# A change to a kernel

A Trainium2 kernel in raw Bass. Each change is traced through the code before it is run; then its result is given, and at the end why.

## The inputs

From the reference program:

~~~python
kernel_name = 'mk_macaron_d2_jaxref_r8_58c84e'
~~~

The reference program's inputs, by name, type and shape:

~~~text
L0_attn_x: float32 [32, 256, 128]
L0_attn_W_qkv: float32 [384, 128]
L0_attn_b_qkv: float32 [384]
L0_ffn_router_w: float32 [128, 8]
L0_ffn_w1: float32 [8, 128, 512]
L0_ffn_b1: float32 [8, 512]
L0_ffn_w2: float32 [8, 512, 128]
L0_ffn_b2: float32 [8, 128]
L0_ffn_gamma: float32 [8, 128]
L0_ffn_beta: float32 [8, 128]
L1_attn_w_q: float32 [128, 1024]
L1_attn_w_k: float32 [128, 1024]
L1_attn_w_v: float32 [128, 1024]
L1_attn_w_o: float32 [1024, 128]
L1_attn_rel_bias_table: float32 [32, 16]
L1_ffn_w_gate: float32 [352, 128]
L1_ffn_w_up: float32 [352, 128]
L1_ffn_w_down: float32 [128, 352]
~~~

## The kernel

This version passes the check below. Parts that the changes do not touch are left out, as marked.

~~~python
from contextlib import ExitStack
import numpy as np
import concourse.bass as bass
import concourse.mybir as mybir
F32 = mybir.dt.float32
F16 = mybir.dt.float16
I32 = mybir.dt.int32
U32 = mybir.dt.uint32
ALU = mybir.AluOpType
ACT = mybir.ActivationFunctionType
AX = mybir.AxisListType
P = 128
D = 128
SEQ = 256
BATCH = 32
TOKENS = BATCH * SEQ
TILES = TOKENS // P
GT = 4
GROUPS = TILES // GT
GN = GT * P
SEQ_TILES = SEQ // P
# ... lines 22 to 50 left out
        self.eng, self.sem, self.n = eng, sem, 0
# ... lines 52 to 54 left out
    def link(self, ins):
        self.n += 1
        ins.then_inc(self.sem, 1)
        self.eng.wait_ge(self.sem, self.n)
def rsqrt_guess(v, chain, y, var, t):
    chain.link(v.tensor_scalar(t.bitcast(I32), var.bitcast(I32), 1, None, ALU.logical_shift_right))
    chain.link(v.tensor_scalar(y.bitcast(I32), t.bitcast(I32), -1.0, RSQRT_MAGIC, ALU.mult, ALU.add))
def newton_step(v, chain, y, var, t):
    chain.link(v.scalar_tensor_tensor(t, y, 1.0, y, ALU.mult, ALU.mult))
    chain.link(v.scalar_tensor_tensor(t, t, -0.5, var, ALU.mult, ALU.mult))
    chain.link(v.scalar_tensor_tensor(y, t, 1.5, y, ALU.add, ALU.mult))
def rsqrt(v, chain, y, var, t):
    rsqrt_guess(v, chain, y, var, t)
    for _ in range(NEWTON_STEPS):
        newton_step(v, chain, y, var, t)
class LayerNorm:
    def __init__(self, mem, rows, eps):
        self.rows, self.eps = rows, eps
        self.stats = mem.sb("ln_stats", [P, rows, 6])
        self.mv = mem.sb("ln_mean_var", [P, rows, 2])
        self.var = mem.sb("ln_var", [P, rows])
        self.tmp = mem.sb("ln_tmp", [P, rows])
        self.rstd = mem.sb("ln_rstd", [P, rows])
    PARTS = 2 + NEWTON_STEPS
    def statistics(self, v, chain, x, first_part=0):
        for part in range(first_part, self.PARTS):
            self.statistics_part(v, chain, x, part)
    def statistics_part(self, v, chain, x, part):
        if part == 0:
            for r in range(self.rows):
                ins = v.bn_stats(self.stats[:, r, :], x(r))
            chain.link(ins)
        elif part == 1:
            for r in range(self.rows):
                ins = v.bn_aggr(self.mv[:, r, :], self.stats[:, r, :])
            chain.link(ins)
            chain.link(v.tensor_scalar(self.var[:], self.mv[:, :, 1], self.eps, None, ALU.add))
# ... lines 92 to 97 stand in the diff
            v.bn_stats(self.stats[:, t, :].rearrange("p t s -> p (t s)"), x_res[:, t, :].rearrange("p t d -> p (t d)"))
    def normalise(self, v, z, x):
        for r in range(self.rows):
            ins = v.tensor_scalar(z(r), x(r), self.mv[:, r, 0:1], self.rstd[:, r:r + 1], ALU.subtract, ALU.mult)
        return ins
def loop_groups(eng, first, last, body):
    if last > first:
        with eng.Fori(first, last) as i:
            body(i)
def there(i, n):
    return not isinstance(i, int) or 0 <= i + n < GROUPS
def loop_and_peel(eng, before, behind, body):
    for i in range(before):
        body(i)
    loop_groups(eng, before, GROUPS - behind, body)
    for i in range(GROUPS - behind, GROUPS):
        body(i)
def decay_attention(nc, name, x_res, ident, wqkv_dram, bqk_dram, bv_dram, decay_dram, combine):
    with ExitStack() as stack:
# ... lines 117 to 127 left out
        ln = LayerNorm(m, GT, 1e-5)
        shift = m.sb("shift", [P, GT])
        if combine:
            combine.allocate(m, GROUPS)
# ... lines 132 to 138 left out
        link = m.sem("link")
        stats_ready, z_ready = m.sem("stats_ready"), m.sem("z_ready")
# ... lines 141 to 157 left out
        def _(v):
            chain = Chain(v, link)
            def statistics(i):
                if combine:
                    combine.add(v, i)
                ln.statistics_part(v, chain, lambda r: x_res[:, i * GT + r, :], 0)
                if there(i, -1):
                    v.wait_ge(z_ready, i)
                ln.statistics(v, chain, None, first_part=1)
                v.scalar_tensor_tensor(shift[:], ln.mv[:, :, 0], -1.0, ln.rstd[:], ALU.mult, ALU.mult).then_inc(stats_ready, 1)
            def values(i):
                v.wait_ge(v_done, i + 1)
                v.tensor_tensor(val[:], v_ps[:], bv[:].unsqueeze(1).to_broadcast([P, GT, D]), ALU.add).then_inc(v_ready, 1)
            def body(i):
# ... lines 172 to 175 left out
                if there(i, 3):
                    statistics(i + 3)
                v.wait_ge(o_done, i + 1)
                xg = x_res[:, bass.ds(i * GT, GT), :]
                v.tensor_tensor(xg, o_ps[:], xg, ALU.add).then_inc(o_free, 1)
# ... lines 181 to 184 left out
            for i in range(3):
                statistics(i)
# ... lines 187 to 190 left out
        def _(act):
            def normalise(i):
                act.wait_ge(stats_ready, i + 1)
                if there(i, -1):
                    act.wait_ge(z_turned, i)
                for r in range(GT):
                    ins = act.activation(z[:, r:r + 1, :], x_res[:, bass.ds(i * GT + r, 1), :], ACT.Identity,
                                         bias=shift[:, r:r + 1], scale=ln.rstd[:, r:r + 1])
# ... lines 199 to 280 left out
EXPERTS = 8
# ... lines 282 to 287 left out
BLOCK_ROWS = BLOCK_TILES * P
REGION = TOKENS + BLOCK_ROWS
ROW = D + 1
STEP = 8
STEPS = TILES // STEP
SET = 2
SET_TILES = SET * BLOCK_TILES
# ... lines 295 to 322 left out
def route_tokens(nc, name, x_res, ident, a, w, dram_rows, scattered, stream):
    with ExitStack() as stack:
# ... lines 325 to 331 left out
        before = m.sb("before", [P, P], F16)
        ones = m.sb("ones", [P, P], F16)
        zeros = m.sb("zeros", [P, SPARE_TILES, ROW])
        slots_f32 = m.sb("slots_f32", [P, TILES * TOP_K + SPARE_TILES])
        slots = m.sb("slots", [P, TILES * TOP_K + SPARE_TILES], U32)
# ... lines 337 to 342 left out
        spread = m.sb("spread", [P, TILES])
        tanh = m.sb("tanh", [P, TILES])
        hot = m.sb("hot", [P, TILES, TOP_K, EXPERTS])
# ... lines 346 to 349 left out
        row = m.sb("row", [P, TILES, TOP_K])
        target = [m.sb(f"target{b}", [P, STEP, TOP_K], U32) for b in range(2)]
        tail = m.sb("tail", [1, EXPERTS], I32)
        ln = LayerNorm(m, STEP, 1e-5)
        shift = m.sb("shift", [P, STEP])
        count = m.sb("count", [P, EXPERTS])
        count_int = m.sb("count_int", [P, EXPERTS], I32)
        blocks = m.sb("blocks", [P, EXPERTS])
# ... lines 358 to 362 left out
        slot_of = slots[:, 0:TILES * TOP_K].rearrange("p (t k) -> p t k", k=TOP_K)
# ... lines 364 to 367 left out
        loaded, link = m.sem("loaded"), m.sem("link")
        stats_ready, z_ready, z_turned, zT_ready = m.sem("stats_ready"), m.sem("z_ready"), m.sem("z_turned"), m.sem("zT_ready")
# ... lines 370 to 377 left out
        def step_pairs(eng, pair, behind_first=None):
# ... lines 379 to 383 left out
        def behind(j, s, n):
            return not isinstance(j, int) or 0 <= 2 * j + s + n < STEPS
        @block.sync
        def _(sp):
# ... lines 388 to 406 left out
            for e in range(EXPERTS):
                at = sp.value_load(tail[0:1, e:e + 1], min_val=0, max_val=EXPERTS * REGION - BLOCK_ROWS)
                sp.dma_start(dram_rows[bass.ds(at, BLOCK_ROWS), :].rearrange("(t p) d -> p t d", p=P),
# ... lines 410 to 414 left out
        def _(v):
            chain = Chain(v, link)
            def statistics(i, first):
                if stream and isinstance(i, int) and i % 2 == 0 and i // 2 < STREAM_PARTS:
                    stream.wait_part(v, i // 2)
                ln.statistics_part(v, chain, lambda r: x_res[:, i * STEP + r, :], 0)
                if not first:
                    v.wait_ge(z_ready, i)
                ln.statistics(v, chain, None, first_part=1)
                v.scalar_tensor_tensor(shift[:], ln.mv[:, :, 0], -1.0, ln.rstd[:], ALU.mult, ALU.mult).then_inc(stats_ready, 1)
            def choose(j, s):
# ... lines 426 to 441 left out
                v.tensor_tensor(both[:], hot[:, tiles, 0, :], hot[:, tiles, 1, :], ALU.add).then_inc(both_ready, 1)
                v.wait_ge(counted, i + 1)
                chain.link(v.tensor_tensor(free[:], f_ps[:], taken[:].unsqueeze(1).to_broadcast([P, STEP, EXPERTS]), ALU.add))
                v.tensor_tensor(taken[:], taken[:], n_ps[:], ALU.add)
# ... lines 446 to 448 left out
                chain.link(v.tensor_reduce(row[:, tiles, :], picked[:], AX.X, ALU.add))
                if behind(j, s, -2):
                    v.wait_ge(scattered[s], j * SCATTERS)
                v.tensor_scalar(target[s][:], row[:, tiles, :], 0.0, None, ALU.add)
                v.tensor_copy(z[s][:, :, :, D:ROW].bitcast(U32), slot_of[:, tiles, :].unsqueeze(3)).then_inc(target_ready, 1)
            def pair(j):
                chain.restart()
                if stream and not isinstance(j, int):
                    for n in range(STREAM_PARTS):
                        stream.wait_part(v, n)
                for s in range(2):
                    if behind(j, s, 1):
                        statistics(j * 2 + s + 1, False)
# ... lines 462 to 467 left out
            def tables():
                chain.link(v.tensor_tensor(count[:], taken[:], region_start[:], ALU.subtract))
                chain.link(v.tensor_scalar(count_int[:], count[:], float(BLOCK_ROWS - 1), None, ALU.add))
                chain.link(v.tensor_scalar(count_int[:], count_int[:], BLOCK_ROWS.bit_length() - 1, None, ALU.logical_shift_right))
                chain.link(v.tensor_copy(blocks[:], count_int[:]))
                for e in range(EXPERTS):
                    chain.link(v.tensor_tensor(first_block[:, e + 1:e + 2], first_block[:, e:e + 1], blocks[:, e:e + 1], ALU.add))
                v.memset(offset[:, EXPERTS:EXPERTS + 1], float(EMPTY_START - (BLOCKS - EMPTY_BLOCKS) * BLOCK_ROWS))
                chain.link(v.scalar_tensor_tensor(offset[:, 0:EXPERTS], first_block[:, 0:EXPERTS], -float(BLOCK_ROWS), region_start[:],
                                                  ALU.mult, ALU.add))
# ... lines 478 to 481 left out
                chain.link(v.tensor_reduce(of_block[:, 0, :], reached[:], AX.X, ALU.add))
                chain.link(v.tensor_scalar(w["expert_of"][:, EXPERTS_AHEAD:], of_block[:, 0, :], -1.0, float(EXPERTS - 1), ALU.add, ALU.min))
                chain.link(v.tensor_tensor(reached[:], reached[:], rise[0:1, :].unsqueeze(1).to_broadcast([1, BLOCKS, EXPERTS + 1]),
                                           ALU.mult))
                chain.link(v.tensor_reduce(of_block[:, 1, :], reached[:], AX.X, ALU.add))
                chain.link(v.scalar_tensor_tensor(w["row_of"][:], block_ids[:], float(BLOCK_ROWS), of_block[:, 1, :], ALU.mult, ALU.add))
# ... lines 488 to 490 left out
            statistics(0, True)
# ... lines 492 to 494 left out
            v.tensor_copy(zeros[:, :, D:ROW].bitcast(U32), slots[:, TILES * TOP_K:TILES * TOP_K + SPARE_TILES].unsqueeze(2))
# ... lines 496 to 501 left out
            v.tensor_scalar(w["gate"][:, 0, :], tanh[:], -0.25, 0.25, ALU.mult, ALU.add)
            chain.link(v.tensor_scalar(w["gate"][:, 1, :], tanh[:], 0.25, 0.25, ALU.mult, ALU.add))
        @block.scalar
        def _(act):
            def normalise(j, s):
                i = j * 2 + s
                act.wait_ge(stats_ready, i + 1)
                if behind(j, s, -2):
                    act.wait_ge(scattered[s], j * SCATTERS)
                for r in range(STEP):
                    ins = act.activation(z[s][:, r:r + 1, 0, 0:D], x_res[:, bass.ds(i * STEP + r, 1), :], ACT.Identity,
                                         bias=shift[:, r:r + 1], scale=ln.rstd[:, r:r + 1])
# ... lines 514 to 526 left out
            def keep_high_w1():
                act.wait_ge(weights_loaded, 16 * 5)
                for e in range(EXPERTS):
                    if e > 0:
                        act.wait_ge(w1_ready, 2 * e)
                    act.activation(w["w1_high"][:, e, :, :], w1[:, e, :, :], ACT.Copy, scale=W1_SCALE).then_inc(w1_ready, 1)
            step_pairs(act, pair, keep_high_w1)
            act.wait_ge(spread_ready, STEPS)
            act.activation(tanh[:], spread[:], ACT.Tanh, scale=0.5).then_inc(tanh_ready, 1)
# ... lines 536 to 583 left out
def run_experts(nc, name, ident, w, dram_rows, dram_results, returned):
    with ExitStack() as stack:
# ... lines 586 to 597 left out
        ln = LayerNorm(m, 2 * SET_TILES, 1e-6)
# ... lines 599 to 601 left out
        link, z_turned, high_ready, low_ready = m.sem("link"), m.sem("z_turned"), m.sem("high_ready"), m.sem("low_ready")
# ... lines 603 to 613 left out
        def set_rings(eng, ring, unrolled=1):
# ... lines 615 to 618 left out
        def behind(j, q, n):
            return not isinstance(j, int) or 0 <= RING * j + q + n < SETS
        def early(n, first):
            return isinstance(n, int) and n < first
        def load_values(table, kind, highest):
            _, values = nc.values_load_multi_w_load_instructions(
                table, engines=[kind], min_val=0, max_val=highest,
                skip_runtime_bounds_check_because="counted up from zero in whole blocks and clamped where the table is made")
# ... lines 627 to 632 left out
        def tiles(b):
            return slice(b * BLOCK_TILES, (b + 1) * BLOCK_TILES)
        @block.sync
        def _(sp):
            def load_rows(n, q):
                starts = load_values(w["row_of"][0:1, bass.ds(n * SET, SET)], mybir.EngineType.SP,
                                     EMPTY_START + EMPTY_BLOCKS * BLOCK_ROWS - BLOCK_ROWS)
                for b, at in enumerate(starts):
                    sp.dma_start(z[q][:, tiles(b), :], dram_rows[bass.ds(at, BLOCK_ROWS), :].rearrange("(t p) d -> p t d", p=P))\
# ... lines 642 to 724 left out
        def _(act):
            def keep_high(n, b, s):
# ... lines 727 to 729 left out
                act.activation(zT_high[s][:, b, :], t_ps[b][:], ACT.Copy, scale=EXPERT_Z_SCALE).then_inc(high_ready, 1)
            def hidden(n, b, e):
                for half in range(HALVES):
                    act.wait_ge(h_done, (n * SET + b) * HALVES + (half + 1))
                    for c in range(half * 2, half * 2 + 2):
                        ins = act.activation(hT[:, b, c, :], h_ps[half][:, c % 2, :], ACT.Gelu, scale=1.0 / (EXPERT_Z_SCALE * W1_SCALE),
# ... lines 736 to 746 left out
            def there_is(j, n):
                return not isinstance(j, int) or 2 * j + n < SETS
# ... lines 749 to 759 left out
        def _(v):
# ... lines 761 to 765 left out
            def residual(n, q):
# ... lines 767 to 769 left out
                v.tensor_tensor(res[s][:], o_ps[s][:], z_b2[q][:], ALU.add).then_inc(o_free, 1)
                v.wait_ge(o_free, n + 1)
                for r in range(SET_TILES):
                    ins = v.bn_stats(ln.stats[:, s * SET_TILES + r, :], res[s][:, r, :])
                chain.link(ins)
                for r in range(SET_TILES):
                    ins = v.bn_aggr(ln.mv[:, s * SET_TILES + r, :], ln.stats[:, s * SET_TILES + r, :])
                chain.link(ins)
            def roots(first, last):
                at = slice(first * SET_TILES, last * SET_TILES)
                chain.link(v.tensor_scalar(ln.var[:, at], ln.mv[:, at, 1], ln.eps, None, ALU.add))
                rsqrt(v, chain, ln.rstd[:, at], ln.var[:, at], ln.tmp[:, at])
            def normalise(n, nth, q):
                s = q % 2
                v.wait_ge(affine_loaded[q], nth * SET_LOADS + SET_LOADS)
                for r in range(SET_TILES):
                    at = s * SET_TILES + r
                    ins = v.scalar_tensor_tensor(scaled[s][:, r, :], res[s][:, r, :], ln.mv[:, at, 0:1],
# ... lines 788 to 791 left out
                for r in range(SET_TILES):
                    at = s * SET_TILES + r
                    ins = v.scalar_tensor_tensor(result[s][:, r, :], scaled[s][:, r, :], ln.rstd[:, at:at + 1],
                                                 affine[q][:, r // BLOCK_TILES, BETA, :], ALU.mult, ALU.add)
                ins.then_inc(result_ready, 1)
            def ring(j):
                chain.restart()
                for q in range(RING):
# ... lines 800 to 804 left out
                    if behind(j, q, -2):
                        if q % 2 == 0:
                            roots(0, 2)
# ... lines 808 to 814 left out
            roots(0, 1)
            normalise(SETS - 2, SETS // RING - 1, RING - 2)
            residual(SETS - 1, RING - 1)
            roots(1, 2)
            normalise(SETS - 1, SETS // RING - 1, RING - 1)
        @block.gpsimd
        def _(pool):
            def add_b2(n, nth, q):
# ... lines 823 to 830 left out
                pool.tensor_tensor(z_b2[q][:].rearrange("p (b t) d -> p b t d", b=SET),
                                   z[q][:, :, 0:D].rearrange("p (b t) d -> p b t d", b=SET),
                                   b2[q][:].unsqueeze(2).to_broadcast(shape), ALU.add).then_inc(zb_ready, 1)
# ... lines 834 to 862 left out
class Combine:
# ... lines 864 to 874 left out
    def load(self, sp, i, first):
        for h in range(self.HALVES):
            if not (isinstance(i, int) and i == 0):
# ... lines 878 to 887 left out
    def load_all(self, sp):
        self.load(sp, 0, 0)
        loop_groups(sp, 1, self.groups, lambda i: self.load(sp, i, 0))
        loop_groups(sp, self.groups, GROUPS, lambda i: self.load(sp, i, self.groups))
    def weigh_second(self, act, i, first=0):
        for r in range(GT):
# ... lines 894 to 897 left out
            ins = act.activation(got, got, ACT.Copy, scale=self.gate[:, 1, t])
        ins.then_inc(self.weighted, 1)
    def add_first(self, v, i, first=0):
        for r in range(GT):
# ... lines 902 to 906 left out
            ins = v.scalar_tensor_tensor(x, got, self.gate[:, 0, t], x, ALU.mult, ALU.add)
        ins.then_inc(self.added_one, 1)
    def add_second(self, eng, i, first=0):
# ... lines 910 to 914 left out
        eng.tensor_tensor(xg, xg, second, ALU.add).then_inc(self.added, 1)
    def add(self, v, i, first=0):
# ... lines 917 to 921 left out
INNER = 352
INNER_CHUNKS = [(c, min(P, INNER - c)) for c in range(0, INNER, P)]
CHUNK_COUNT = len(INNER_CHUNKS)
PAD = CHUNK_COUNT * P - INNER
# ... lines 926 to 932 left out
class Fp4:
    def __init__(self, mem, name, width):
        self.width, self.blocks = width, width // FP4_BLOCK
        self.peak = mem.sb(name + "_peak", [P, self.blocks])
        self.scale = mem.sb(name + "_scale", [P, self.blocks])
        self.inverse = mem.sb(name + "_inverse", [P, self.blocks])
        self.ratio = mem.sb(name + "_ratio", [P, width])
        self.power = mem.sb(name + "_power", [P, width])
        self.steps = mem.sb(name + "_steps", [P, width])
    def blocked(self, ap):
        return ap.rearrange("p (n b) -> p n b", b=FP4_BLOCK)
    def per_block(self, ap):
        return ap.unsqueeze(2).to_broadcast([P, self.blocks, FP4_BLOCK])
    def peaks(self, v, src):
        return v.tensor_reduce(self.peak[:], self.blocked(src), AX.X, ALU.max, apply_absolute_value=True)
    def scales_of_peaks(self, v, chain):
        chain.link(v.tensor_scalar(self.scale[:], self.peak[:], 1.0 / FP4_MAX, 1e-12, ALU.mult, ALU.max))
        chain.link(v.reciprocal(self.inverse[:], self.scale[:]))
# ... lines 951 to 954 left out
    def divide(self, eng, src):
        return eng.tensor_tensor(self.blocked(self.ratio[:]), self.blocked(src), self.per_block(self.inverse[:]), ALU.mult)
# ... lines 957 to 959 left out
    def round_up(self, eng):
        return eng.tensor_tensor(self.steps[:], self.ratio[:], self.power[:], ALU.add)
    def round_back(self, eng):
        return eng.tensor_tensor(self.steps[:], self.steps[:], self.power[:], ALU.subtract)
# ... lines 964 to 967 left out
    def rescale(self, eng, out):
        return eng.tensor_tensor(self.blocked(out), self.blocked(self.steps[:]), self.per_block(self.scale[:]), ALU.mult)
class Fp4Stream:
    def __init__(self, mem, name, width, peak):
        self.width, self.blocks, self.peak = width, width // FP4_BLOCK, peak
        self.raised = mem.sb(name + "_raised", [P, self.blocks])
        self.scale = mem.sb(name + "_scale", [P, self.blocks])
        self.inverse = mem.sb(name + "_inverse", [P, self.blocks])
        self.ratio = mem.sb(name + "_ratio", [P, width])
        self.steps = mem.sb(name + "_steps", [P, width])
    def blocked(self, ap):
        return ap.rearrange("p (n b) -> p n b", b=FP4_BLOCK)
    def per_block(self, ap, blocks):
        return ap.unsqueeze(2).to_broadcast([P, blocks, FP4_BLOCK])
    def peaks(self, v, src):
        return v.tensor_reduce(self.peak, self.blocked(src), AX.X, ALU.max, apply_absolute_value=True)
    def raised_scales(self, v, floor):
        return v.scalar_tensor_tensor(self.raised[:], self.peak, 1.0 / FP4_MAX / JUST_UNDER_1,
                                      floor[:].to_broadcast([P, self.blocks]), ALU.mult, ALU.max)
    def scales(self, v, floor):
        return v.scalar_tensor_tensor(self.scale[:], self.peak, 1.0 / FP4_MAX, floor[:].to_broadcast([P, self.blocks]),
                                      ALU.mult, ALU.max)
    def invert(self, v):
        return v.reciprocal(self.inverse[:], self.raised[:])
    def divide(self, eng, src, part=0, parts=1):
        at, size, blocks = self.width // parts * part, self.width // parts, self.blocks // parts
        inverse = self.inverse[:, part * blocks:(part + 1) * blocks]
        return eng.tensor_tensor(self.blocked(self.ratio[:, at:at + size]), self.blocked(src[:, at:at + size]),
                                 self.per_block(inverse, blocks), ALU.mult)
    def size(self, act, sized, part=0, parts=1):
        at, size = self.width // parts * part, self.width // parts
        return act.activation(sized, self.ratio[:, at:at + size], ACT.Abs, scale=STEP_SCALE)
    def round_up(self, v, sized, part=0, parts=1):
        at, size = self.width // parts * part, self.width // parts
        return v.scalar_tensor_tensor(self.steps[:, at:at + size], sized, ROUND, self.ratio[:, at:at + size], ALU.max, ALU.add)
    def round_back(self, v, sized, part=0, parts=1):
# ... lines 1004 to 1011 stand in the diff
    def __init__(self, m, w_up_gate, w_down, ident, a):
        self.w_up_gate, self.w_down, self.ident, self.a = w_up_gate, w_down, ident, a
        self.rows = m.sb("rows", [P, self.HALVES + INNER])
        self.quant = Fp4(m, "w", self.HALVES + INNER)
        self.t_ps = [m.ps(f"w_ps{n}", [P, CHUNK_COUNT * P]) for n in range(3)]
        self.loaded, self.zeroed, self.quantised = m.sem("w_loaded"), m.sem("w_zeroed"), m.sem("w_quantised")
        self.turned, self.kept = m.sem("w_turned"), m.sem("w_kept")
    def load(self, sp):
        sp.wait_ge(self.zeroed, 1)
        for n, w in enumerate((self.a["w_gate"], self.a["w_up"])):
            for c, (at, rows_here) in enumerate(INNER_CHUNKS):
                col = (n * CHUNK_COUNT + c) * P
                sp.dma_start(self.rows[0:rows_here, col:col + P], w[at:at + rows_here, :]).then_inc(self.loaded, 16)
        sp.dma_start(self.rows[:, self.HALVES:self.HALVES + INNER], self.a["w_down"]).then_inc(self.loaded, 16)
    def zero(self, v):
        v.memset(self.rows[:], 0.0).then_inc(self.zeroed, 1)
    def quantise(self, v, chain):
# ... lines 1029 to 1032 left out
        self.quant.rescale(v, self.rows[:]).then_inc(self.quantised, 1)
    def turn(self, pe):
        pe.wait_ge(self.quantised, 1)
        for n in range(2):
            for c in range(CHUNK_COUNT):
                col = (n * CHUNK_COUNT + c) * P
                ins = pe.transpose(self.t_ps[n][:, c * P:(c + 1) * P], self.rows[:, col:col + P], self.ident[:])
            ins.then_inc(self.turned, 1)
        for c, (at, size) in enumerate(INNER_CHUNKS):
            ins = pe.transpose(self.t_ps[2][0:size, c * P:(c + 1) * P], self.rows[:, self.HALVES + at:self.HALVES + at + size],
                               self.ident[:])
        ins.then_inc(self.turned, 1)
    def keep(self, act):
        act.wait_ge(self.turned, 3)
        for n in range(2):
            act.activation(self.w_up_gate[:, n * INNER:(n + 1) * INNER], self.t_ps[n][:, 0:INNER], ACT.Copy).then_inc(self.kept, 1)
# ... lines 1049 to 1055 stand in the diff
        z = m.sb("z", [P, GT * D])
        zq = m.sb("zq", [P, GT * D])
        zqT = m.sb("zqT", [P, GN])
        z_sizes = m.sb("z_sizes", [P, GT * D])
        silu = m.sb("silu", [P, PAIR, INNER])
        h = m.sb("h", [P, GT * INNER])
        hq = m.sb("hq", [P, GT * INNER + PAD])
        hqT = [m.sb(f"hqT{b}", [P, CHUNK_COUNT, P]) for b in range(2)]
        shift = m.sb("shift", [P, TILES])
        floor = m.sb("floor", [P, 1])
        gate_ps = m.ps("gate_ps", [P, PAIR, 512])
        up_ps = m.ps("up_ps", [P, PAIR, 512])
        t_ps = m.ps("t_ps", [P, GN])
        o_ps = m.ps("o_ps", [P, GT, D])
        size_ps = m.ps("size_ps", [P, PAIR, 512])
        HALVES = GT // PAIR
        HALF_W = PAIR * INNER
        h_sizes = [size_ps[:, r % PAIR, 0:INNER] for r in range(GT)]
        quant_h = Fp4Stream(m, "h", GT * INNER, size_ps[:, 0, INNER:INNER + GT * INNER // FP4_BLOCK])
        quant_z = Fp4Stream(m, "z", GT * D, size_ps[:, 1, INNER:INNER + GT * D // FP4_BLOCK])
        link, pad_ready, stats_ready = m.sem("link"), m.sem("pad_ready"), m.sem("stats_ready")
# ... lines 1077 to 1080 left out
        h_rounded, hq_ready = m.sem("h_rounded"), m.sem("hq_ready")
        h_turned, hqT_ready, o_done, o_free = m.sem("h_turned"), m.sem("hqT_ready"), m.sem("o_done"), m.sem("o_free")
# ... lines 1083 to 1087 left out
        def _(sp):
# ... lines 1089 to 1094 left out
            if out_dram is not None:
                loop_groups(sp, 0, GROUPS, store)
                sp.wait_ge(stored, 16 * GROUPS)
        @block.vector
        def _(v):
# ... lines 1100 to 1112 left out
            def hidden(i, half):
# ... lines 1114 to 1117 left out
                at = half * HALF_W
                v.tensor_tensor(h[:, at:at + HALF_W].rearrange("p (r n) -> p r n", n=INNER), silu[:],
                                up_ps[:, :, 0:INNER], ALU.mult).then_inc(h_ready, 1)
            def h_scales(i):
                v.wait_ge(h_ready, (i + 1) * HALVES)
                chain.link(quant_h.peaks(v, h[:]))
                chain.link(quant_h.raised_scales(v, floor))
                quant_h.invert(v).then_inc(h_inverted, 1)
            def h_round(i, half):
                if half == 0:
                    v.wait_ge(h_sized, i * GT + 1)
                    if there(i, -1):
                        v.wait_ge(hq_ready, i)
                    quant_h.scales(v, floor)
                for r in range(half * PAIR, half * PAIR + PAIR):
                    if r > 0:
                        v.wait_ge(h_sized, i * GT + (r + 1))
                    chain.link(quant_h.round_up(v, h_sizes[r], r, GT))
                    quant_h.round_back(v, h_sizes[r], r, GT).then_inc(h_rounded, 1)
            def add_output(i):
                v.wait_ge(o_done, i + 1)
                xg = x_res[:, bass.ds(i * GT, GT), :]
                v.scalar_tensor_tensor(xg, o_ps[:], 0.5, xg, ALU.mult, ALU.add).then_inc(o_free, 1)
            def body(i):
                chain.restart()
                hidden(i, 0)
                if there(i, -1):
                    h_round(i - 1, 0)
                if there(i, 1):
                    z_round(i + 1)
                if there(i, -1):
                    h_round(i - 1, 1)
                hidden(i, 1)
                h_scales(i)
                if there(i, -2):
                    add_output(i - 2)
                if there(i, 2):
                    z_scales(i + 2)
            v.sem_inc(o_free, 1)
            chain.restart()
# ... lines 1158 to 1169 stand in the diff
            groups_in_order(v, body)
            chain.restart()
            raw_for_attention(0)
            for half in range(HALVES):
                h_round(GROUPS - 1, half)
            raw_for_attention(1)
            add_output(GROUPS - 2)
            raw_for_attention(2)
            add_output(GROUPS - 1)
        @block.gpsimd
        def _(pool):
            def z_divide(i):
                pool.wait_ge(z_inverted, i + 1)
                if there(i, -1):
                    pool.wait_ge(z_rounded, i)
                quant_z.divide(pool, z[:]).then_inc(z_divided, 1)
            def z_rescale(i):
# ... lines 1187 to 1189 left out
                quant_z.rescale(pool, zq[:]).then_inc(zq_ready, 1)
            def h_divide(i):
                pool.wait_ge(h_inverted, i + 1)
                for half in range(HALVES):
                    quant_h.divide(pool, h[:], half, HALVES).then_inc(h_divided, 1)
            def h_rescale(i):
                pool.wait_ge(h_rounded, (i + 1) * GT)
                if there(i, -1):
                    pool.wait_ge(h_turned, i * GT)
                quant_h.rescale(pool, hq[:, 0:GT * INNER]).then_inc(hq_ready, 1)
            def body(i):
                if there(i, 1):
                    z_rescale(i + 1)
                if there(i, -1):
                    h_rescale(i - 1)
                h_divide(i)
                if there(i, 2):
                    z_divide(i + 2)
            pool.memset(hq[:, GT * INNER:GT * INNER + PAD], 0.0).then_inc(pad_ready, 1)
# ... lines 1209 to 1221 stand in the diff
                                         bias=shift[:, t], scale=ln.rstd[:, t])
                ins.then_inc(z_ready, 1)
            def z_size(i):
                act.wait_ge(z_divided, i + 1)
                if there(i, -1):
                    act.wait_ge(z_rounded, i)
                quant_z.size(act, z_sizes[:]).then_inc(z_sized, 1)
            def h_size(i, r):
                if r % PAIR == 0:
                    act.wait_ge(h_divided, i * HALVES + (r // PAIR + 1))
                if r == 1 and there(i, 2):
                    act.wait_ge(z_inverted, i + 3)
                if r >= PAIR:
                    act.wait_ge(h_rounded, i * GT + (r - PAIR + 1))
                quant_h.size(act, h_sizes[r], r, GT).then_inc(h_sized, 1)
# ... lines 1237 to 1241 left out
            def gates(i, half):
# ... lines 1243 to 1245 left out
                act.activation(silu[:], gate_ps[:, :, 0:INNER], ACT.Silu).then_inc(silu_ready, 1)
            def h_turn(i, r):
                act.wait_ge(h_turned, i * GT + (r + 1))
                act.activation(hqT[r % 2][:], t_ps[:, 0:CHUNK_COUNT * P].rearrange("p (c t) -> p c t", t=P),
                               ACT.Copy).then_inc(hqT_ready, 1)
            def finish(i):
                if not isinstance(i, int) or i >= 2:
# ... lines 1253 to 1277 left out
            act.wait_ge(stats_ready, 1)
# ... lines 1279 to 1284 left out
            last = GROUPS - 1
            finish(GROUPS)
# ... lines 1287 to 1294 left out
        def _(pe):
# ... lines 1296 to 1302 left out
                    ins = pe.transpose(t_ps[:, r * P:(r + 1) * P], zq[:, r * D:(r + 1) * D], ident[:])
                ins.then_inc(z_turned, 1)
            def project(ps, done, half, n):
                for q in range(PAIR):
                    r = half * PAIR + q
                    ins = pe.matmul(ps[:, q, 0:INNER], zqT[:, r * P:(r + 1) * P], w_up_gate[:, n * INNER:(n + 1) * INNER],
                                    start=True, stop=True)
                ins.then_inc(done, 1)
            def project_gate(i, half):
                pe.wait_ge(zqT_ready, i + 1)
                if there(i, -1) or half > 0:
                    pe.wait_ge(silu_ready, i * HALVES + half)
                project(gate_ps, gate_done, half, 0)
            def project_up(i, half):
                if there(i, -1) or half > 0:
# ... lines 1318 to 1325 stand in the diff
                        pe.wait_ge(zqT_ready, GROUPS)
                if there(i, -1) or r > 0:
                    pe.wait_ge(hqT_ready, i * GT + r)
                for c, (at, _) in enumerate(INNER_CHUNKS):
                    ins = pe.transpose(t_ps[:, c * P:(c + 1) * P], hq[:, r * INNER + at:r * INNER + at + P], ident[:])
                ins.then_inc(h_turned, 1)
            def down(i, r):
                pe.wait_ge(hqT_ready, i * GT + (r + 1))
                if r == 0:
                    pe.wait_ge(o_free, i + 1)
                for c, (_, size) in enumerate(INNER_CHUNKS):
                    ins = pe.matmul(o_ps[:, r, :], hqT[r % 2][0:size, c, :], w_down[0:size, c, :],
                                    start=(c == 0), stop=(c == CHUNK_COUNT - 1))
                if r == GT - 1:
# ... lines 1340 to 1367 left out
            last = GROUPS - 1
# ... lines 1369 to 1380 left out
PROBS = 8
# ... lines 1382 to 1394 left out
FIRST_BANK = ((Q, 0), (Q, 1), (V, 0), (V, 2))
SECOND_BANK = ((K, 0), (K, 1), (V, 1), (V, 3))
# ... lines 1397 to 1399 left out
class PositionBias:
# ... lines 1401 to 1427 left out
    def turn_round(self, act):
        act.wait_ge(self.skewed, 16 * SEQ_TILES)
        for t in range(SEQ_TILES):
            act.activation(self.bias[:, t, :, :], self.reversed[:, t, :, ::-1], ACT.Copy, scale=SCORE_SCALE).then_inc(self.bias_ready, 1)
# ... lines 1432 to 1435 left out
def combine_and_prepare(nc, name, x_res, ident, bias, w_up_gate, w_down, norms, combine, a):
    with ExitStack() as stack:
# ... lines 1438 to 1440 left out
        link = m.sem("link")
        if combine:
            combine.allocate(m, GROUPS)
# ... lines 1444 to 1453 left out
        def _(act):
# ... lines 1455 to 1468 left out
            if combine:
                weigh_groups(C1_TURN_AT, GROUPS)
        @block.gpsimd
        def _(pool):
            if combine:
                combine.add_second(pool, 0)
                loop_groups(pool, 1, GROUPS, lambda i: combine.add_second(pool, i))
        @block.vector
        def _(v):
            chain = Chain(v, link)
            def statistics(i):
                v.wait_ge(combine.added, i + 1)
                norms.raw(v, i * GT, GT, x_res)
            def complete(i):
                combine.add_first(v, i)
                statistics(i - C1_STATS_LAG)
# ... lines 1485 to 1491 left out
            if combine:
                loop_groups(v, C1_QUANTISE_AT, GROUPS, complete)
                for i in range(GROUPS - C1_STATS_LAG, GROUPS):
                    statistics(i)
# ... lines 1496 to 1510 left out
def bias_attention(nc, name, x_res, ident, bias, norms, weights, raw_done):
    with ExitStack() as stack:
# ... lines 1513 to 1519 left out
        shift = m.sb("shift", [P, TILES])
# ... lines 1521 to 1529 left out
        parts = [m.sb(f"parts{b}", [P, 2, SEQ_TILES, SEQ], F16) for b in range(PROBS)]
# ... lines 1531 to 1537 left out
        link = m.sem("link")
        stats_ready, z_ready, act_done, act_taken = m.sem("stats_ready"), m.sem("z_ready"), m.sem("act_done"), m.sem("act_taken")
# ... lines 1540 to 1556 left out
        HIGH, LOW = range(2)
        def kept(g, part, use):
            of, n = use
            return (val[g % 2][:, part, n, :], VALUE_SCALE / (Z_SCALE * B_SCALE)) if of == V else \
                (qkT[g % 2][:, part, of, n, :], QK_SCALE / (Z_SCALE * A_SCALE))
        def last_group(i):
            return isinstance(i, int) and i == GROUPS - 1
# ... lines 1564 to 1569 left out
        def first_group(i):
            return isinstance(i, int) and i == 0
# ... lines 1572 to 1587 left out
        def a_heads(n):
            first = n // 2 * 2 * QUAD + n % 2
            return slice(first, n // 2 * 2 * QUAD + 2 * QUAD, 2)
# ... lines 1591 to 1607 left out
        def early(i, k, n):
            return isinstance(i, int) and i * GROUP_UNITS + k < n
# ... lines 1610 to 1618 left out
        def _(sp):
# ... lines 1620 to 1626 left out
            def turn_parts(i, k):
# ... lines 1628 to 1632 left out
                sp.dma_start_transpose(probT[k % TURNS][:].rearrange("p a t c q -> p (a t c) q"),
                                       parts[k % PROBS][:].rearrange("p a t n -> p (a t n)")).then_inc(turned[k % TURNS], 16)
# ... lines 1635 to 1639 left out
            loop_groups(sp, 1, GROUPS, group)
        @block.vector
        def _(v):
# ... lines 1643 to 1647 left out
            def biased_max(i, k):
# ... lines 1649 to 1653 left out
                for t in range(SEQ_TILES):
                    ins = v.tensor_tensor_reduce(neg[k % NEGS][:, t, :], s_ps[k % SCORES][:, t, :], bias[:, t, h, :], -1.0 / SCORE_SCALE, HUGE,
                                                 ALU.add, ALU.min, neg_max[k % NEGS][:, t:t + 1])
# ... lines 1657 to 1660 left out
            def low_part(i, k):
                v.wait_ge(part_high[0], pair_use(i, k))
                for t in range(SEQ_TILES):
                    ins = v.scalar_tensor_tensor(parts[k % PROBS][:, LOW, t, :], prob[k % PROBS][:, t, :],
                                                 scaled_inverse[k % PROBS][:, t:t + 1], parts[k % PROBS][:, HIGH, t, :], ALU.mult, ALU.subtract)
                ins.then_inc(part_low[0], 1)
            def keep_low_second(i, g, n):
                v.wait_ge(v_high, second_number(i, g, n))
                (high, scale), (low, _) = (kept(g, part, SECOND_BANK[n]) for part in (HIGH, LOW))
                v.scalar_tensor_tensor(low, v_ps[:], scale, high, ALU.mult, ALU.subtract).then_inc(v_taken, 1)
# ... lines 1671 to 1674 left out
            def keep_low_first(i, g, n):
                v.wait_ge(high_ready, first_number(i, g, n))
                (high, scale), (low, _) = (kept(g, part, FIRST_BANK[n]) for part in (HIGH, LOW))
                v.scalar_tensor_tensor(low, act_ps[:], scale, high, ALU.mult, ALU.subtract).then_inc(act_taken, 1)
            def add_output(i, b):
                v.wait_ge(o_turned[b], i + 1)
                xs = x_res[:, bass.ds(i * GT + b * SEQ_TILES, SEQ_TILES), :]
                v.tensor_tensor(xs, o_ps[b][:, 1, :].rearrange("p (t d) -> p t d", d=D), xs, ALU.add).then_inc(o_added[b], 1)
# ... lines 1683 to 1706 left out
            norms.raw(v, raw_done, TILES - raw_done, x_res)
            chain.link(v.memset(norms.tmp[:], 0.0))
            norms.statistics(v, chain, None, first_part=1)
            v.scalar_tensor_tensor(shift[:], norms.mv[:, :, 0], -1.0, norms.rstd[:], ALU.mult, ALU.mult).then_inc(stats_ready, 1)
# ... lines 1711 to 1725 left out
            loop_groups(v, 1, GROUPS - 1, lambda i: body(i, False, True))
            body(GROUPS - 1, False, False)
            last = GROUPS - 1
# ... lines 1729 to 1732 left out
        def _(act):
            def normalise(i):
                for r in range(GT):
                    t = bass.ds(i * GT + r, 1)
                    ins = act.activation(z[:, r:r + 1, :], x_res[:, t, :], ACT.Identity, bias=shift[:, t], scale=norms.rstd[:, t])
                ins.then_inc(z_ready, 1)
            def high_part(i, k):
# ... lines 1740 to 1742 left out
                act.activation(parts[k % PROBS][:, HIGH, :, :], prob[k % PROBS][:], ACT.Copy).then_inc(part_high[1], 1)
            def exponent(i, k):
# ... lines 1745 to 1747 left out
                for t in range(SEQ_TILES):
                    ins = act.activation(prob[k % PROBS][:, t, :], neg[k % NEGS][:, t, :], ACT.Exp, bias=neg_max[k % NEGS][:, t:t + 1],
                                         scale=-1.0, accum_out=total[k % PROBS][:, t:t + 1])
                ins.then_inc(exp_ready, 1)
            def take_high_z(number):
                act.wait_ge(act_done, number + 1)
                act.activation(zT[:, 0, :], act_ps[:], ACT.Copy, scale=Z_SCALE).then_inc(high_ready, 1)
            def take_high_first(i, g, n):
                act.wait_ge(act_done, first_number(i, g, n))
                high, scale = kept(g, HIGH, FIRST_BANK[n])
                act.activation(high, act_ps[:], ACT.Copy, scale=scale).then_inc(high_ready, 1)
            def take_high_second(i, g, n):
                act.wait_ge(v_done, second_number(i, g, n))
                high, scale = kept(g, HIGH, SECOND_BANK[n])
                act.activation(high, v_ps[:], ACT.Copy, scale=scale).then_inc(v_high, 1)
            def keep_output(i, b):
# ... lines 1764 to 1766 left out
                act.activation(outT[b][:], o_ps[b][:, 0, :], ACT.Copy, scale=OUT_SCALE).then_inc(o_kept[b], 1)
# ... lines 1768 to 1787 left out
            for of in (Q, K):
                act.activation(wqk_high[:, of], wqk[:, of], ACT.Copy, scale=A_SCALE).then_inc(qk_high, 1)
            for m_done, n in enumerate(FOLD_ORDER):
                act.wait_ge(b_done, m_done + 1)
                act.activation(b_high[:, a_heads(n), :], a_bank(n), ACT.Copy, scale=B_SCALE).then_inc(b_high_kept, 1)
            act.wait_ge(stats_ready, 1)
# ... lines 1794 to 1801 left out
            loop_groups(act, 1, GROUPS - 1, lambda i: body(i, False, True))
            body(GROUPS - 1, False, False)
            last = GROUPS - 1
# ... lines 1805 to 1808 left out
        def _(pool):
            def high_part(i, k):
# ... lines 1811 to 1815 left out
                for t in range(SEQ_TILES):
                    ins = pool.tensor_scalar(parts[k % PROBS][:, HIGH, t, :], prob[k % PROBS][:, t, :], inverse[k % PROBS][:, t:t + 1],
# ... lines 1818 to 1826 left out
            def low_part(i, k):
                pool.wait_ge(part_high[1], pair_use(i, k))
                pool.tensor_tensor(parts[k % PROBS][:, LOW, :, :], prob[k % PROBS][:], parts[k % PROBS][:, HIGH, :, :], ALU.subtract)\
# ... lines 1830 to 1840 left out
            loop_groups(pool, 1, GROUPS - 1, lambda i: body(i, True))
            body(GROUPS - 1, False)
            low_part(GROUPS - 1, GROUP_UNITS - 1)
        @block.tensor
        def _(pe):
            def turn_z(i, number):
                pe.wait_ge(z_ready, i + 1)
                if not (isinstance(i, int) and i == 0):
# ... lines 1849 to 1856 left out
            def project(out, g, use):
                src = zT if g <= 1 else keyT
                of, n = use
                if of == V:
                    toks, heads = slice(n * P, (n + 1) * P), slice(g * QUAD, (g + 1) * QUAD)
# ... lines 1862 to 1870 left out
            def project_second(i, g, n):
                number = second_number(i, g, n)
                if not (isinstance(number, int) and number == 1):
# ... lines 1874 to 1879 left out
            def scores(i, k):
# ... lines 1881 to 1886 left out
                toks = slice(b * SEQ, (b + 1) * SEQ)
                passes = ((HIGH, HIGH), (HIGH, LOW), (LOW, HIGH))
                for t in range(SEQ_TILES):
                    rows = slice(b * SEQ + t * P, b * SEQ + (t + 1) * P)
                    for n, (q_part, k_part) in enumerate(passes):
                        for h in range(2):
                            half = slice(h * D_HEAD, (h + 1) * D_HEAD)
# ... lines 1894 to 1897 left out
            def outputs(i, k):
# ... lines 1899 to 1906 left out
                cols = slice(hd * D, (hd + 1) * D)
# ... lines 1908 to 1936 left out
            for n in FOLD_ORDER:
                for j, h in enumerate(range(HEADS)[a_heads(n)]):
                    rows = slice(h % 2 * D_HEAD, h % 2 * D_HEAD + D_HEAD)
# ... lines 1940 to 1952 left out
            loop_groups(pe, 1, GROUPS - 1, lambda i: body(i, False, True))
            body(GROUPS - 1, False, False)
            last = GROUPS - 1
# ... lines 1956 to 1961 left out
class Stream:
# ... lines 1963 to 1966 left out
    def load_part(self, eng, n):
        per = TILES // STREAM_PARTS
# ... lines 1969 to 1975 left out
def build(nc, a, out):
    x_dram = a["x"].rearrange("(t p) d -> p t d", p=P)
    out_dram = out.rearrange("(t p) d -> p t d", p=P)
    with ExitStack() as stack:
        m = Memory(nc, stack, "top_", clears=False)
        x_res = m.sb("x_res", [P, TILES, D])
        ident = m.sb("ident", [P, P])
        stream = Stream(m, x_res, ident, x_dram, a["ident"])
        w_up_gate = m.sb("w_up_gate", [P, 2 * INNER])
        w_down = m.sb("w_down", [P, CHUNK_COUNT, P])
        bias = m.sb("bias", [P, SEQ_TILES, HEADS, SEQ])
        norms = LayerNorm(m, TILES, 1e-5)
        dram_rows, dram_results = sparse_buffers(nc)
        routes = {"gate": m.sb("gate", [P, TOP_K, TILES])}
# ... lines 1990 to 2063 left out
~~~

## The check

Each version is built for the chip and then run in the instruction-level simulator with its race detector on. The run must end, and the outputs must be finite and agree with the reference within bounds. A version can fail by a data race, a semaphore race, a deadlock, NaN or inf, wrong values, a read of memory that it has not written, or a refusal by the build. The simulator fills memory that was never written with NaN and refuses most reads of bytes that still belong to an earlier tile.

## Change 1, to the kernel above

~~~diff
--- before.py
+++ after.py
@@ -92,6 +92,14 @@
             rsqrt_guess(v, chain, self.rstd[:], self.var[:], self.tmp[:])
         else:
             newton_step(v, chain, self.rstd[:], self.var[:], self.tmp[:])
+    def aggregate(self, v, first, count):
+        for r in range(first, first + count):
+            ins = v.bn_aggr(self.mv[:, r, :], self.stats[:, r, :])
+        return ins
+    def roots(self, v, chain, first, count):
+        span = slice(first, first + count)
+        chain.link(v.tensor_scalar(self.var[:, span], self.mv[:, span, 1], self.eps, None, ALU.add))
+        rsqrt(v, chain, self.rstd[:, span], self.var[:, span], self.tmp[:, span])
     def raw(self, v, first, count, x_res):
         for r in range(count):
             t = bass.ds(first + r, 1)
@@ -1004,8 +1012,10 @@
         at, size = self.width // parts * part, self.width // parts
         steps = self.steps[:, at:at + size]
         return v.scalar_tensor_tensor(steps, sized, ROUND, steps, ALU.max, ALU.subtract, reverse1=True)
-    def rescale(self, eng, out):
-        return eng.tensor_tensor(self.blocked(out), self.blocked(self.steps[:]), self.per_block(self.scale[:], self.blocks), ALU.mult)
+    def rescale(self, eng, out, part=0, parts=1):
+        at, size, blocks = self.width // parts * part, self.width // parts, self.blocks // parts
+        scale = self.scale[:, part * blocks:(part + 1) * blocks]
+        return eng.tensor_tensor(self.blocked(out[:, at:at + size]), self.blocked(self.steps[:, at:at + size]), self.per_block(scale, blocks), ALU.mult)
 class Fp4Weights:
     HALVES = 2 * CHUNK_COUNT * P
     LOADS = 16 * (2 * CHUNK_COUNT + 1)
@@ -1049,7 +1059,8 @@
         for c, (_, size) in enumerate(INNER_CHUNKS):
             act.activation(self.w_down[0:size, c, :], self.t_ps[2][0:size, c * P:(c + 1) * P], ACT.Copy).then_inc(self.kept, 1)
         act.wait_ge(self.kept, 2 + CHUNK_COUNT)
-RAW_BESIDE_END = (8, 12, 28)
+RAW_BESIDE_END = (8, 12, 18)
+FIRST_TILES, TILES_BESIDE_SCALES = 2 * GT, 24
 def fp4_ffn(nc, name, x_res, ident, w_up_gate, w_down, ln, raw_there, out_dram, attention):
     with ExitStack() as stack:
         m = Memory(nc, stack, name)
@@ -1158,12 +1169,21 @@
             chain.link(v.memset(floor[:], FP4_FLOOR))
             if not raw_there:
                 ln.raw(v, 0, TILES, x_res)
+            def shifts(first, count):
+                span = slice(first, first + count)
+                v.scalar_tensor_tensor(shift[:, span], ln.mv[:, span, 0], -1.0, ln.rstd[:, span], ALU.mult, ALU.mult).then_inc(stats_ready, 1)
             chain.link(v.memset(ln.tmp[:], 0.0))
-            ln.statistics(v, chain, None, first_part=1)
-            v.scalar_tensor_tensor(shift[:], ln.mv[:, :, 0], -1.0, ln.rstd[:], ALU.mult, ALU.mult).then_inc(stats_ready, 1)
+            chain.link(ln.aggregate(v, 0, FIRST_TILES))
+            ln.roots(v, chain, 0, FIRST_TILES)
+            shifts(0, FIRST_TILES)
+            ln.aggregate(v, FIRST_TILES, TILES_BESIDE_SCALES)
             z_scales(0)
+            rest = FIRST_TILES + TILES_BESIDE_SCALES
+            chain.link(ln.aggregate(v, rest, TILES - rest))
             z_round(0)
             z_scales(1)
+            ln.roots(v, chain, FIRST_TILES, TILES - FIRST_TILES)
+            shifts(FIRST_TILES, TILES - FIRST_TILES)
             def raw_for_attention(n):
                 if attention:
                     ln.raw(v, sum(RAW_BESIDE_END[:n]), RAW_BESIDE_END[n], x_res)
@@ -1209,13 +1229,20 @@
             z_divide(0)
             z_rescale(0)
             z_divide(1)
+            def h_rescale_by_tile(i):
+                for r in range(GT):
+                    pool.wait_ge(h_rounded, i * GT + (r + 1))
+                    pool.wait_ge(h_turned, (i - 1) * GT + (r + 1))
+                    quant_h.rescale(pool, hq[:, 0:GT * INNER], r, GT).then_inc(hq_ready, 1)
             groups_in_order(pool, body)
-            h_rescale(GROUPS - 1)
+            h_rescale_by_tile(GROUPS - 1)
         @block.scalar
         def _(act):
             def normalise(i):
                 if there(i, -1):
                     act.wait_ge(z_divided, i)
+                if isinstance(i, int) and i * GT == FIRST_TILES:
+                    act.wait_ge(stats_ready, 2)
                 for r in range(GT):
                     t = bass.ds(i * GT + r, 1)
                     ins = act.activation(z[:, r * D:(r + 1) * D], x_res[:, t, :].rearrange("p t d -> p (t d)"), ACT.Identity,
@@ -1318,8 +1345,9 @@
                     pe.wait_ge(h_ready, i * HALVES + half)
                 project(up_ps, up_done, half, 1)
             def h_turn(i, r):
+                if r == 0 or not there(i, 1):
+                    pe.wait_ge(hq_ready, i + (min(r + 2, GT) if not there(i, 1) else 1))
                 if r == 0:
-                    pe.wait_ge(hq_ready, i + 1)
                     if there(i, 2):
                         pe.wait_ge(zqT_ready, i + 3)
                     else:
~~~

### Trace

1. The diff, hunk by hunk.
 - `LayerNorm` gains `aggregate` (stats to mv, over a tile range) and `roots` (var, rstd and tmp, over a span).
 - `Fp4Stream.rescale` takes `part, parts`, slicing out, steps and scale.
 - `RAW_BESIDE_END` goes from (8, 12, 28) to (8, 12, 18); `FIRST_TILES` = 8 and `TILES_BESIDE_SCALES` = 24 are new.
 - The Vector prologue splits the statistics into tiles 0-7, 8-31 and 32-63; `stats_ready` rises twice.
 - On Pool, the last group's rescale is done in four tiles, `hq_ready` rises four times, and `h_turned` is waited per tile.
 - `normalise` on Scalar waits `stats_ready` 2 at group 2.
 - `h_turn` on PE waits `hq_ready` per tile in the last group.

2. Is the split arithmetic the same as before? TILES = 8192/128 = 64 and GROUPS = 16. The old part 1 did bn_aggr, the var add and, by the indentation of line 92, `rsqrt_guess`; parts 2 to NEWTON_STEPS+1 then did one Newton step each. `rsqrt` does one guess and NEWTON_STEPS steps, so the count matches. `roots` passes `self.var[:, span]` and similar slices, the form `run_experts` already gives `rsqrt`. Spans: aggregate covers 0-7, 8-31 and 32-63 (rest = 32, count 32); roots and shifts cover 0-7 and 8-63 (count 56). Each tile is covered once.

3. Are same-engine dependencies on Vector ordered? The Trainium skill's VectorE page says the DRAIN does not make a read-after-write safe. Stats written by `ln.raw` precede `chain.link(v.memset(ln.tmp[:], 0.0))`. The Vector queue is strict FIFO, and the memset's wait stands before the first bn_aggr. `chain.link(ln.aggregate(v, 0, FIRST_TILES))` attaches to the last of eight bn_aggr, then waits; `roots` reads mv 0-7 after it. Inside `roots` and `rsqrt` every instruction is linked, so `shifts(0, 8)` reads finished rstd.

4. `ln.aggregate(v, FIRST_TILES, TILES_BESIDE_SCALES)` has no link. Can `roots(8, 56)` read mv 8-31 too early? Between them stands `chain.link(ln.aggregate(v, rest, TILES - rest))`, a later instruction of the same queue whose completion is waited for. `shifts(0, 8)` is unlinked as well, but reads mv and rstd 0-7, which nothing in the prologue writes again. The unlinked calls add nothing to `link`, so `Chain.n` stays equal to the increments.

5. Does Scalar read a tile while Vector writes it? After `stats_ready` 1, Scalar reads shift and rstd for groups 0 and 1, tiles 0-7. Vector then writes tiles 8-63, which are disjoint bytes. Group 2 is tiles 8-11: `i * GT == FIRST_TILES` gives 2*4 = 8, so it waits for 2. Later groups follow in Scalar's own program order.

6. That wait needs i to be a Python int at 2. `groups_in_order` and Scalar's prologue are left out. What is printed: `body` uses `there(i, -2)`, always true for a loop variable, with `add_output(i - 2)`, so groups 0 and 1 must be peeled for the passing Vector stream. `finish` tests `not isinstance(i, int) or i >= 2`, consistent with the same peel on Scalar. With body(0) and body(1) as ints, a lead of one, two or three groups makes group 2 an int call. The suspicion closes as far as the lines show.

7. Can the second wait deadlock? `normalise(2)` first waits `z_divided` 2. `z_divide(1)` on Pool needs `z_inverted` 2, from `z_scales(1)`, and `z_rounded` 1, from `z_round(0)`. When that wait passes, Vector is beyond every cross-engine wait of its prologue; what remains is `roots` and `shifts(8, 56)`, waiting only on `link`. `z_scales(0)` needs `normalise(0)`, hence `stats_ready` 1, which precedes it. No cycle is there.

8. `rescale` with parts: width is 4*352 = 1408, so with parts 4, size is 352 and at is 0, 352, 704, 1056. FP4_BLOCK is not printed. A block must divide rows of 352 and of 128, so it is at most 32. For 16: 88 blocks, 22 per part, and 22*16 = 352. For 32: 44 blocks, 11 per part. Slices match exactly. `z_rescale` keeps part 0 of 1, the old operands. All operands (hq, steps, scale) are `m.sb`, which is legal for Pool.

9. Last group on Pool, i = 15. r = 0 waits `h_rounded` 61 and `h_turned` 57; r = 3 waits 64 and 60. Tile r of steps is written by `round_back`, whose increment makes 60+r+1. `quant_h.scales` is issued before the first `round_up`, whose link is waited for, so scale is complete by 61. Vector writes steps r+1 while Pool reads steps r: disjoint.

10. May hq tile 0 be overwritten at `h_turned` 57? PE transposes columns r*352+at to +128 for at 0, 128 and 256, so turn r reads 384 columns, 32 of them in tile r+1. Tile r is therefore read by turns r and r-1 of group 14. `(i - 1) * GT + (r + 1)` = 56+r+1 covers both. For r = 1, 58 covers turns (14,0) and (14,1).

11. The reverse: turn (15, r) reads tiles r and r+1. Groups 0-14 give `hq_ready` 15; tiles 0-3 bring it to 16, 17, 18, 19. PE waits 15 + min(r+2, 4): 17, 18, 19, 19. Turn 0 reads columns 0-383 and has tiles 0 and 1; turn 2 has tile 3. Turn 3 ends in the pad columns 1408-1439, set once by memset. The suspected 32-column overlap is closed by `min(r + 2, GT)`. For earlier or loop-variable groups, only r == 0 waits, for i + 1, as before.

12. Do the extra `hq_ready` increments disturb others? `h_round(15, 0)` waits for 15, reached at group 14's whole rescale in body(15) on Pool; the by-tile ones follow it. Only Pool increments this semaphore.
 For liveness, PE's turns of group 14 precede those of 15, and need `hq_ready` 15 plus Scalar's hqT copies, not group 15's rescale. So 57-60 arrive, then 16-19. Vector's `h_rounded` 63 and 64 follow Scalar's `h_size`, which needs `h_rounded` 61 and 62 as before.

13. `RAW_BESIDE_END`: raw tiles 0-7, 8-19 and 20-37, sum 38. The highest group is 9, whose output was added long before groups 14 and 15 finish. Stats are not read again in this phase. `bias_attention` does `norms.raw(v, raw_done, TILES - raw_done, x_res)`; with 38 it does 26 more. The call site that sets `raw_done` is left out. A literal there would leave tiles 38-47 stale, but no printed line says so.

14. Weighing: no fault follows from the printed lines. The riskiest access is PE's 384-column read of hq while Pool still writes the last group's tiles; `pe.wait_ge(hq_ready, i + (min(r + 2, GT) ...))` orders it, and the per-tile `h_turned` wait orders the overwrite. What remains open is the unseen peel on Scalar and the `raw_done` argument. The forecast is that the version passes.

Verdict before the run: it passes the check (chance of passing: 90 in 100).

### Result

The version passed the check. It also gave the right result on a Trainium2 chip.

## Why change 1 passed

A near version failed with a data race:

~~~text
RaceCondition: Single-core race (core 0)
READ(p4_hq) without proper synchronization with prior op WRITE(p4_hq) which is Pool instruction #793, but this READ is only synchronized with Pool instructions through #792.
Prior Instruction I-21774 :  PL TensorTensor wait:S[p4_h_turned]>=58 out=[dt.float32@p4_hq_set+352:[[1440, 128], [1, 352]]] in=[dt.float32@p4_h_steps_set+352:[[1408, 128], [1, 352]], dt.float32@p4_h_scale_set+22:[[88, 128], [1, 22], [0, 16]]] op=AluOpType.mult  update:S[p4_hq_ready]++1
[cut]
~~~

From that version to this one:

~~~diff
--- before.py
+++ after.py
@@ -1347,5 +1347,5 @@
             def h_turn(i, r):
                 if r == 0 or not there(i, 1):
-                    pe.wait_ge(hq_ready, i + (r + 1 if not there(i, 1) else 1))
+                    pe.wait_ge(hq_ready, i + (min(r + 2, GT) if not there(i, 1) else 1))
                 if r == 0:
                     if there(i, 2):
~~~

The weak point is the last group's rescale, now written to `hq` one 352-column tile at a time, while PE still transposes 128-column chunks. Turn r reads from r*352 through r*352+383, because the third chunk starts at 256. Its last 32 columns lie in tile r+1, or in the pad for r = 3. For group 15, `hq_ready` stands at 15 before the four tile writes raise it to 16, 17, 18 and 19. `pe.wait_ge(hq_ready, i + (min(r + 2, GT) ...))` therefore waits for 17, 18, 19, 19, which covers both tiles each turn reads.

The near version waited for `r + 1`, so turn 0 needed only 16. The message names the unordered write as Pool #793, at `p4_hq_set+352`, 352 wide, waiting `h_turned` for 58: tile 1 of group 15. The read was synchronized only through #792, likely tile 0, so it is likely turn 0's chunk at column 256, reading 352 to 383. The cut message does not print the reader.

The opposite direction holds through `pool.wait_ge(h_turned, (i - 1) * GT + (r + 1))`: tile 1 waits for 58, after group 14's turns 0 and 1. The deciding rule comes from the code's column arithmetic and the message.

The trace in hindsight. The forecast was right. Step 11 decided it: 384 columns read against 352 written per increment, closed by waits of 17, 18, 19, 19; step 10 closed the overwrite side. Step 6 rested on the left-out peel of the Scalar stream, step 7 partly on the left-out body of `z_scales`, and step 13 left the `raw_done` argument open because its call site is not printed. The pass settles the last as far as the check's values reach. The message's `[88, 128]` and `[0, 16]` show blocks of 16, one of the two sizes tried in step 8.

To carry over. When a whole-buffer write is split into tiles with one increment each, compute every reader's full column range, including chunks rounded up past the tile edge. Check that both its wait and the writer's reuse wait count the last tile touched.
